# A change to a kernel

A Trainium2 kernel in raw Bass. Each change is traced through the code before it is run; then its result is given, and at the end why.

## The inputs

The reference program's inputs, by name, type and shape:

~~~text
x: int32 [8, 512]
L0_tok_W: float32 [8000, 192]
L0_attn_time_decay: float32 [192]
L0_attn_time_first: float32 [192]
L0_attn_time_mix_k: float32 [1, 1, 192]
L0_attn_time_mix_v: float32 [1, 1, 192]
L0_attn_time_mix_r: float32 [1, 1, 192]
L0_attn_Wk: float32 [192, 192]
L0_attn_Wv: float32 [192, 192]
L0_attn_Wr: float32 [192, 192]
L0_attn_Wo: float32 [192, 192]
L0_ffn_w_router: float32 [4, 192]
L0_ffn_gamma1: float32 [192]
L0_ffn_beta1: float32 [192]
L0_ffn_w1: float32 [1344, 192]
L0_ffn_b1: float32 [1344]
L0_ffn_w2: float32 [384, 960]
L0_ffn_b2: float32 [384]
L1_attn_ln1_w: float32 [192]
L1_attn_ln1_b: float32 [192]
L1_attn_ln2_w: float32 [192]
L1_attn_ln2_b: float32 [192]
L1_attn_in_proj_w: float32 [902, 192]
L1_attn_conv_w: float32 [512, 4]
L1_attn_conv_b: float32 [512]
L1_attn_dt_bias: float32 [6]
L1_attn_A_log: float32 [6]
L1_attn_D_skip: float32 [6]
L1_attn_ssm_norm_w: float32 [384]
L1_attn_out_proj_w: float32 [192, 384]
L1_attn_fc1_w: float32 [768, 192]
L1_attn_fc2_w: float32 [192, 384]
L1_ffn_Wr: float32 [192, 8]
L1_ffn_w1: float32 [8, 192, 768]
L1_ffn_w3: float32 [8, 192, 768]
L1_ffn_w2: float32 [8, 768, 192]
L1_ffn_s1: float32 [192, 768]
L1_ffn_s3: float32 [192, 768]
L1_ffn_s2: float32 [768, 192]
~~~

## The kernel

This version passes the check below. Parts that the changes do not touch are left out, as marked.

~~~python
from contextlib import ExitStack, contextmanager
import concourse.bass as bass
from concourse import mybir
ALU = mybir.AluOpType
ACT = mybir.ActivationFunctionType
F32 = mybir.dt.float32
BF16 = mybir.dt.bfloat16
I32 = mybir.dt.int32
AX_X = mybir.AxisListType.X
P = 128
C = 192
CH = C // 2
# ... lines 13 to 15 left out
J = T // P
# ... lines 17 to 107 left out
class MoeInputs:
    def __init__(self, sb):
# ... lines 110 to 112 left out
        self.w2_mlp = sb("w2_mlp", [P, FC1_TILES, C])
        self.w2_other = sb("w2_other", [P, FC1_TILES, C])
# ... lines 115 to 124 left out
def front_order():
# ... lines 126 to 131 left out
    order = turned(0) + projected("k", 0) + turned(1) + projected("v", 0) + projected("r", 0)
    for p in range(PAIRSEQ):
        order += projected("k", p + 1) + turned(p + 2) + projected("v", p + 1) + projected("r", p + 1) + routed(p - 1)
    return order + routed(PAIRSEQ - 1)
def embed_and_route(kit, a, x1, bands, dealt, moe):
    nc = kit.nc
    R = B * EXPERTS0
    with kit.phase() as ctx:
# ... lines 140 to 151 left out
        kT = sb("kT", [P, 3, T])
# ... lines 153 to 188 left out
        (small_in, w_loaded, rows_ready, folded, zeroed, cleared, var_ready, rstd_ready, xn_ready, w_psum, w_read,
# ... lines 190 to 197 left out
        order = front_order()
        place = {key: n for n, key in enumerate(order)}
# ... lines 200 to 222 left out
        def _(pool):
# ... lines 224 to 229 left out
            def roots(n):
                for i in range(n, n + 2):
                    pool.wait_ge(var_ready, i + 1)
                    ln_rstd(kit, pool, rstd[:, i % 2, :], var_eps[:, i % 2, :]).then_inc(rstd_ready, 1)
# ... lines 234 to 262 left out
        def _(dve):
            normed = [0]
            def norm_pair(p, into):
# ... lines 266 to 268 left out
                for u in range(2):
                    s = 2 * p + u
                    ln_stats(dve, kit.h[:, s * J:(s + 1) * J, :], stats[:, u], mv[:, u], var_eps[:, u], 1e-5)\
                        .then_inc(var_ready, 1)
                for u in range(2):
                    s = 2 * p + u
                    dve.wait_ge(rstd_ready, n + u + 1)
# ... lines 276 to 286 left out
            def exponents(p):
                dve.drain()
                dve.wait_ge(w_read, place[("k", p, 2)] + 1)
                for i in range(3):
                    dve.tensor_tensor_scan(omax[:, i, 1:T + 1], decay[:, i:i + 1].broadcast_to([P, T]), kT[:, i, :],
                                           NEG_HUGE, ALU.add, ALU.max)
                dve.drain()
                dve.tensor_tensor(now[:, :, :], kT[:, :, :], omax[:, :, 0:T], ALU.subtract).then_inc(met, 1)
# ... lines 295 to 435 left out
        def _(pe):
# ... lines 437 to 529 left out
            pe.wait_ge(w_read, len(order))
# ... lines 531 to 540 left out
        def _(act):
            def bank(key):
                act.wait_ge(w_psum, place[key] + 1)
                return ps_w[:, place[key] % BANKS_A, :]
            def turned(p):
                if p > 1:
                    act.wait_ge(w_psum, place[("r", p - 2, 2)] + 1)
                for i in range(3):
                    act.activation(xT[:, p % 2, i, 1:T + 1], bank(("x", p, i)), ACT.Copy).then_inc(w_read, 1)
            def keys(p, i):
                if p > 0:
                    act.wait_ge(met, p)
                act.activation(kT[:, i, :], bank(("k", p, i)), ACT.Copy).then_inc(w_read, 1)
            def values(p, i):
                if p > 1:
                    act.wait_ge(z_ready, p - 1)
                act.activation(vT[:, p % 2, i, :], bank(("v", p, i)), ACT.Copy).then_inc(w_read, 1)
            def gates(p):
                if p > 1:
                    act.wait_ge(z_ready, p - 1)
                for i in range(3):
                    act.activation(gate[:, p % 2, i, :], bank(("r", p, i)), ACT.Sigmoid).then_inc(w_read, 1)
            def exps(p):
                act.wait_ge(gaps_ready, 3 * p + 1)
                act.activation(away[:, :, :], away[:, :, :], ACT.Exp, scale=-1.0).then_inc(exps_ready, 1)
                act.wait_ge(gaps_ready, 3 * p + 2)
                act.activation(fresh[:, :, :], fresh[:, :, :], ACT.Exp).then_inc(exps_ready, 1)
                act.wait_ge(gaps_ready, 3 * p + 3)
                act.activation(now[:, :, :], now[:, :, :], ACT.Exp).then_inc(exps_ready, 1)
            def inverse(p):
                act.wait_ge(den_ready, p + 1)
                act.activation(fresh[:, :, :], now[:, :, :], ACT.Ln).then_inc(exps_ready, 1)
                act.wait_ge(exps_ready, 5 * p + 4)
                act.activation(fresh[:, :, :], fresh[:, :, :], ACT.Exp, scale=-1.0).then_inc(exps_ready, 1)
            def routed(p):
                for u in range(2):
                    if p > 0:
                        act.wait_ge(logit_psum, 2 * (p - 1) + u + 1)
                    for c in range(2):
                        n = P if c == 0 else C - P
                        act.activation(x1T[0:n, u, c, :], bank(("t", p, u, c))[0:n, :], ACT.Copy).then_inc(w_read, 1)
            turned(0)
            for i in range(3):
                keys(0, i)
            turned(1)
            values(0, 0)
            exps(0)
            values(0, 1)
            values(0, 2)
            gates(0)
            for p in range(PAIRSEQ):
                if p + 1 < PAIRSEQ:
                    for i in range(3):
                        keys(p + 1, i)
                    if p + 2 < PAIRSEQ:
                        turned(p + 2)
                    inverse(p)
                    for i in range(3):
                        values(p + 1, i)
                    gates(p + 1)
                    exps(p + 1)
                else:
                    inverse(p)
                if p > 0:
                    routed(p - 1)
            routed(PAIRSEQ - 1)
            act.wait_ge(shifted, 1)
            act.activation(probs[:, :, :], probs[:, :, :], ACT.Exp).then_inc(exp_ready, 1)
HEADS, HD = 12, C // 12
MLP = 4 * C
FC1_TILES = MLP // P
QSCALE = HD ** -0.5
G3 = HEADS // 4
PAIRS = 6
STACK = PAIRS * HD
QUERY_SLOTS = ((0, 1, 2), (3, 4), (5,))
KEY_SLOTS = ((0, 3, 5), (1, 4), (2,))
STACK_LOADS = 2 * PAIRS
LIVE_E = 8
NS = HEADS * J
GS = 4 * J
LEAD = GS + 4
BETWEEN = 8
# ... lines 624 to 631 stand in the diff
        prev, here, ahead = t > 0, t < B, t + 1 < B
        if here:
            order += [("mlp", t, m) for m in range(3)]
        if prev:
            order.append(("at", t - 1, 2))
        if here:
            order += [("mlp", t, m) for m in range(3, 5)]
        if prev:
            order += [("xa", t - 1, c) for c in range(2)]
        if not here:
            order += [("out", t - 1, k) for k in range(2)]
# ... lines 643 to 649 stand in the diff
        out = [("out", t - 1, k) for k in range(2)] if prev else []
        if by_end:
            order += qk[0:2] + out[0:1] + qk[2:3] + [("mx", t, 1), ("at", t, 0)] + out[1:2]
        else:
            order += out[0:1] + qk + [("mx", t, 1)] + out[1:2] + [("at", t, 0)]
        order.append(("mx", t, 2))
        if ahead:
            order += [("v", t + 1, j) for j in range(3)]
        order.append(("at", t, 1))
        if ahead:
            order += [("v", t + 1, 3), ("mx", t + 1, 0)]
    return order
def read_by_act(key):
    return key[0] in ("y", "mlp", "xa")
def moe_attention_ffn(kit, a, x1, bands, moe, ssm, spread):
    nc = kit.nc
    with kit.phase() as ctx:
        sb, ps = tile_maker(nc, ctx), psum_maker(nc, ctx)
        gamma, beta, w1, w2_mlp, w2_att, b2 = moe.gamma, moe.beta, moe.w1, moe.w2_mlp, moe.w2_att, moe.b2
        stats, mv, var_eps, rstd, y = moe.stats, moe.mv, moe.var_eps, moe.rstd, moe.y
        yT = sb("yT", [CH + 1, 2, T])
        parts = sb("parts", [P, G3, 3, T], BF16)
        rest = sb("rest", [P, T])
        qT = sb("qT", [STACK + 1, HEADS, T], BF16)
        kT = sb("c_kT", [STACK + 1, HEADS, T], BF16)
        v = sb("v", [P, 2, J, HEADS, 32])
        row_max = sb("row_max", [P, HEADS, J])
        neg_max = sb("neg_max", [P, HEADS, J])
        max_rows = sb("max_rows", [4 * J, G3, P], BF16)
        mlp = sb("mlp", [P, 2, FC1_TILES, T])
        e = sb("e", [P, LIVE_E, T])
        att = sb("att", [P, 2, T])
        rden = sb("rden", [P, J, 4])
        xa = sb("xa", [P, J, C])
        xaT = sb("xaT", [CH, 2, T])
        o = sb("o", [P, J, C])
        ps_w = ps("c_ps_w", [P, BANKS, T])
# ... lines 687 to 695 stand in the diff
        parts_out = [kit.sem(f"c_parts_out{g}") for g in range(G3)]
        stack_in = [kit.sem(f"c_stack_in{g}") for g in range(G3)]
        order = work_order()
        place = {key: n for n, key in enumerate(order)}
        filled = {key: sum(k[0] != "out" for k in order[:n + 1]) for n, key in enumerate(order)}
        ended = work_order(by_end=True)
        by_act = {key: sum(map(read_by_act, ended[:n + 1])) for n, key in enumerate(ended)}
        by_dve = {key: n + 1 - by_act[key] for n, key in enumerate(ended)}
        block = ctx.enter_context(nc.Block())
        def bank(key):
            return ps_w[:, place[key] % BANKS, :]
        def reads(key):
            return (w_by_act, by_act[key]) if read_by_act(key) else (w_by_dve, by_dve[key])
        @block.sync
        def _(sp):
            loads = ssm.loads(a)
            for dst, src in loads:
                sp.dma_start(dst, src).then_inc(next_in, 16)
            def parts_to_scratch(t, g):
                sp.wait_ge(qk_split, t * G3 + g + 1)
                if t > 0:
                    sp.wait_ge(stack_in[g], t * STACK_LOADS * 16)
                sp.dma_start(spread[g], parts[:, g, :, :]).then_inc(parts_out[g], 16)
            def stacks_from_scratch(t, g):
                heads, q_at, k_at = slice(4 * g, 4 * g + 4), spread[g, 0:P // 2], spread[g, P // 2:P]
                sp.wait_ge(parts_out[g], t * 16 + 16)
                if t > 0:
                    sp.wait_ge(s_psum, (t - 1) * NS + (g + 1) * GS)
                for s in range(3):
                    for at in QUERY_SLOTS[s]:
                        sp.dma_start(qT[at * HD:(at + 1) * HD, heads, :],
                                     q_at[:, s, :].rearrange("(i d) n -> d i n", d=HD)).then_inc(stack_in[g], 16)
                    for at in KEY_SLOTS[s]:
                        sp.dma_start(kT[at * HD:(at + 1) * HD, heads, :],
                                     k_at[:, s, :].rearrange("(i d) n -> d i n", d=HD)).then_inc(stack_in[g], 16)
            def maxima_to_queries(t, g):
                sp.wait_ge(mxT_ready, t * G3 + g + 1)
                sp.dma_start(qT[STACK:STACK + 1, 4 * g:4 * g + 4, :], max_rows[:, g, :]).then_inc(max_placed[g], 16)
            parts_to_scratch(0, 0)
            parts_to_scratch(0, 1)
            stacks_from_scratch(0, 0)
            parts_to_scratch(0, 2)
            stacks_from_scratch(0, 1)
            stacks_from_scratch(0, 2)
            maxima_to_queries(0, 0)
            for t in range(B):
                ahead = t + 1 < B
                if ahead:
                    for g in range(2):
                        parts_to_scratch(t + 1, g)
                maxima_to_queries(t, 1)
                if ahead:
                    parts_to_scratch(t + 1, 2)
                    stacks_from_scratch(t + 1, 0)
                maxima_to_queries(t, 2)
                if ahead:
                    stacks_from_scratch(t + 1, 1)
                    maxima_to_queries(t + 1, 0)
                    stacks_from_scratch(t + 1, 2)
            sp.wait_ge(next_in, 16 * len(loads))
        @block.gpsimd
        def _(pool):
            def finish_y(t):
                blocks = slice(t * J, (t + 1) * J)
                if t > 0:
                    pool.wait_ge(var_ready, t)
                    ln_rstd(kit, pool, rstd[:, :], var_eps[:, :]).then_inc(rstd_ready, 1)
                    pool.wait_ge(yn_ready, t)
                    pool.tensor_tensor(y[:, :, 0:C], y[:, :, 0:C], gamma[:, :].unsqueeze(1).broadcast_to([P, J, C]), ALU.mult)
                    pool.drain()
                    pool.tensor_tensor(y[:, :, 0:C], y[:, :, 0:C], beta[:, :].unsqueeze(1).broadcast_to([P, J, C]), ALU.add)
                    pool.drain()
                for n, (lo, hi) in enumerate(BANDS):
                    pool.tensor_tensor(y[:, :, lo:hi], y[:, :, lo:hi], bc(bands[:, 0, blocks, n], hi - lo), ALU.mult)
                pool.tensor_copy(y[:, :, C], bands[:, 0, blocks, 0]).then_inc(y_ready, 1)
            def finish_h(t):
                blocks = slice(t * J, (t + 1) * J)
                pool.tensor_tensor(kit.h[:, blocks, :], kit.h[:, blocks, :], x1[:, blocks, :], ALU.add)
                pool.wait_ge(o_read, 2 * t + 2)
                for n, (lo, hi) in enumerate(BANDS):
                    pool.tensor_tensor(o[:, :, lo:hi], o[:, :, lo:hi], bc(bands[:, 1, blocks, n], hi - lo), ALU.mult)
# ... lines 777 to 782 stand in the diff
                    finish_y(t + 2)
                if t > 0:
                    finish_h(t - 1)
            finish_h(B - 1)
        @block.vector
        def _(dve):
            def norm_stats(t):
                blocks = slice(t * J, (t + 1) * J)
                dve.drain()
                ln_stats(dve, x1[:, blocks, :], stats, mv, var_eps, 1e-6).then_inc(var_ready, 1)
            def norm_apply(t):
                blocks = slice(t * J, (t + 1) * J)
                dve.wait_ge(rstd_ready, t)
                dve.wait_ge(w_psum, filled["y", t - 1, 1])
                ln_apply(dve, y[:, :, 0:C], x1[:, blocks, :], mv, rstd).then_inc(yn_ready, 1)
            def split_high(t, g):
                key = ("qk", t, g)
                qk, hml = bank(key), parts[:, g]
                dve.wait_ge(w_psum, filled[key])
                if t > 0:
                    dve.wait_ge(parts_out[g], t * 16)
                dve.tensor_copy(hml[:, 0, :], qk)
                dve.drain()
                dve.tensor_tensor(rest[:, :], qk, hml[:, 0, :], ALU.subtract).then_inc(w_by_dve, 1)
            def split_low(g):
                hml = parts[:, g]
                dve.drain()
                dve.tensor_copy(hml[:, 1, :], rest[:, :])
                dve.drain()
                dve.tensor_tensor(hml[:, 2, :], rest[:, :], hml[:, 1, :], ALU.subtract).then_inc(qk_split, 1)
            def v_copy(t, j):
                key = ("v", t, j)
                dve.wait_ge(w_psum, filled[key])
                dve.tensor_copy(v[:, t % 2, j, :, 0:HD], bank(key)[:, 0:C].rearrange("p (h d) -> p h d", h=HEADS))\
                   .then_inc(w_by_dve, 1)
            def row_maximum(t, n):
                dve.wait_ge(m_psum, t * NS + n + 1)
                dve.tensor_reduce(row_max[:, n // J, n % J:n % J + 1], ps_m[:, n % 2, :], AX_X, ALU.max)\
                   .then_inc(m_read, 1)
            def negate_maxima(g):
                dve.drain()
                dve.tensor_scalar(neg_max[:, 4 * g:4 * g + 4, :], row_max[:, 4 * g:4 * g + 4, :], -1.0, None,
                                  ALU.mult).then_inc(mx_ready, 1)
            def place_maxima(t, g):
                key = ("mx", t, g)
                dve.wait_ge(w_psum, filled[key])
                if t > 0:
                    dve.wait_ge(max_placed[g], t * 16)
                dve.tensor_copy(max_rows[:, g, :], bank(key)[0:4 * J, 0:P]).then_inc(w_by_dve, 1)
                dve.drain()
                dve.sem_inc(mxT_ready, 1)
            def over_sum(t, g):
                key = ("at", t, g)
                got = bank(key).rearrange("p (j i d) -> p j i d", j=J, i=4)
                dve.drain()
                dve.wait_ge(w_psum, filled[key])
                dve.reciprocal(rden[:, :, :], got[:, :, :, HD])
                dve.drain()
                for i in range(4):
                    last = dve.tensor_tensor(xa[:, :, (4 * g + i) * HD:(4 * g + i + 1) * HD], got[:, :, i, 0:HD],
                                             bc(rden[:, :, i], HD), ALU.mult)
                last.then_inc(w_by_dve, 1)
            def o_copy(t, k):
                key = ("out", t, k)
                dve.wait_ge(out_psum, 2 * t + k + 1)
                if t > 0 and k == 0:
                    dve.wait_ge(h_done, t)
                dve.tensor_tensor(o[:, 2 * k:2 * k + 2, :], bank(key).rearrange("p (m n) -> p m n", m=2)[:, :, 0:C],
                                  b2[:, 0:1, :].broadcast_to([P, 2, C]), ALU.add).then_inc(w_by_dve, 1)
                dve.drain()
                dve.sem_inc(o_read, 1)
            def between(t):
                for n in range(LEAD, LEAD + BETWEEN):
                    if n == LEAD + 2:
                        over_sum(t - 1, 2)
                    row_maximum(t, n)
# ... lines 859 to 865 stand in the diff
                            row_maximum(t + 1, to - NS)
                        if to == 2 * GS - 1:
                            negate_maxima(1)
                        if to == 3 * GS - 1:
                            negate_maxima(2)
                        if to == 4 * GS - 1 and ahead:
                            negate_maxima(0)
                    if ahead and n in (4, 7, 11):
                        split_high(t + 1, (4, 7, 11).index(n))
                    if ahead and n in (5, 9, 13):
                        split_low((5, 9, 13).index(n))
                    if prev and n == 8:
                        o_copy(t - 1, 0)
                    if n == 12:
                        place_maxima(t, 1)
                    if t + 2 < B and n == 19:
                        norm_stats(t + 2)
                    if n == 22:
                        over_sum(t, 0)
                    if prev and n == 25:
                        o_copy(t - 1, 1)
                    if n == 27:
                        place_maxima(t, 2)
                    if t + 2 < B and n == 30:
                        norm_apply(t + 2)
                    if ahead and n in (33, 35, 37):
                        v_copy(t + 1, (n - 33) // 2)
                    if n == 39:
                        over_sum(t, 1)
                    if ahead and n == 41:
                        v_copy(t + 1, 3)
# ... lines 897 to 917 stand in the diff
                turn(t)
            over_sum(B - 1, 2)
            for k in range(2):
                o_copy(B - 1, k)
        @block.tensor
        def _(pe):
            def free(key):
                if place[key] >= BANKS:
                    pe.wait_ge(*reads(order[place[key] - BANKS]))
            def y_transpose(t, c):
                key = ("y", t, c)
                pe.wait_ge(y_ready, t + 1)
                free(key)
                for j in range(J):
                    last = pe.transpose(bank(key)[0:CH + c, j * P:(j + 1) * P], y[:, j, c * CH:(c + 1) * CH + c],
                                        kit.ident[:, :])
                last.then_inc(w_psum, 1)
            def qk(t, g):
                key, here = ("qk", t, g), slice(MLP + g * P, MLP + (g + 1) * P)
                if g == 0:
                    pe.wait_ge(*reads(("y", t, 1)))
                free(key)
                for c in range(2):
                    last = pe.matmul(bank(key), w1[0:CH + c, c, here], yT[0:CH + c, c, :], start=c == 0, stop=c == 1)
                last.then_inc(w_psum, 1)
            def values(t, j):
                key = ("v", t, j)
                free(key)
                for c in range(2):
                    last = pe.matmul(bank(key)[:, 0:C], yT[0:CH + c, c, j * P:(j + 1) * P],
                                     w1[0:CH + c, c, MLP + 2 * C:], start=c == 0, stop=c == 1)
                last.then_inc(w_psum, 1)
            def mlp_tile(t, m):
                key = ("mlp", t, m)
                free(key)
                for c in range(2):
                    last = pe.matmul(bank(key), w1[0:CH + c, c, m * P:(m + 1) * P], yT[0:CH + c, c, :],
                                     start=c == 0, stop=c == 1)
                last.then_inc(w_psum, 1)
            def maxima(t, n):
                h, j = n // J, n % J
                if n % GS == 0:
                    pe.wait_ge(stack_in[n // GS], (t + 1) * STACK_LOADS * 16)
                if t * NS + n >= 2:
                    pe.wait_ge(m_read, t * NS + n - 1)
                pe.matmul(ps_m[:, n % 2, :], qT[0:STACK, h, j * P:(j + 1) * P], kT[0:STACK, h, :],
                          start=True, stop=True).then_inc(m_psum, 1)
            def max_transpose(t, g):
                key = ("mx", t, g)
                pe.wait_ge(mx_ready, t * G3 + g + 1)
                free(key)
                pe.transpose(bank(key)[0:4 * J, 0:P], neg_max[:, 4 * g:4 * g + 4, :], kit.ident[:, :])\
                  .then_inc(w_psum, 1)
            def scores(t, n):
                g, kc, h = n // GS, n // 4 % J, n // GS * 4 + n % 4
                if t * NS + n >= 2:
                    pe.wait_ge(e_ready, t * NS + n - 1)
                if n % GS == 0:
                    pe.wait_ge(max_placed[g], t * 16 + 16)
                pe.matmul(ps_s[:, n % 2, :], kT[:, h, kc * P:(kc + 1) * P], qT[:, h, :],
                          start=True, stop=True).then_inc(s_psum, 1)
            def weigh(t, grp):
                g, kc = grp // J, grp % J
                if grp == 0:
                    pe.wait_ge(*reads(("v", t, 3)))
                pe.wait_ge(e_ready, t * NS + 4 * grp + 4)
                if kc == 0 and t * G3 + g > 0:
                    pe.wait_ge(a_read, t * G3 + g)
                for i in range(4):
                    last = pe.matmul(ps_a[32 * i:32 * i + 32, :], v[:, t % 2, kc, 4 * g + i, :],
                                     e[:, (4 * grp + i) % LIVE_E, :], start=kc == 0, stop=kc == J - 1,
                                     tile_position=(0, 32 * i))
                last.then_inc(av_done, 1)
            def att_transpose(t, g):
                key, u = ("at", t, g), (t * G3 + g) % 2
                pe.wait_ge(a_read, t * G3 + g + 1)
                free(key)
                for j in range(J):
                    last = pe.transpose(bank(key)[:, j * P:(j + 1) * P], att[:, u, j * P:(j + 1) * P], kit.ident[:, :])
                last.then_inc(w_psum, 1)
            def xa_transpose(t, c):
                key = ("xa", t, c)
                pe.wait_ge(*reads(("at", t, 2)))
                free(key)
                for j in range(J):
                    last = pe.transpose(bank(key)[0:CH, j * P:(j + 1) * P], xa[:, j, c * CH:(c + 1) * CH],
                                        kit.ident[:, :])
                last.then_inc(w_psum, 1)
            def out_part(t, k, part):
                key, r = ("out", t, k), part // 2
                j = 2 * k + r
                if part == 0:
                    pe.wait_ge(*reads(("xa", t, 1)))
                    free(key)
                out_j = bank(key)[:, r * 256:r * 256 + C]
                if part % 2 == 0:
                    for m in range(4):
                        pe.matmul(out_j, mlp[:, t % 2, m, j * P:(j + 1) * P], w2_mlp[:, m, :], start=m == 0, stop=False)
                    return
                for m in range(4, FC1_TILES):
                    pe.matmul(out_j, mlp[:, t % 2, m, j * P:(j + 1) * P], w2_mlp[:, m, :], start=False, stop=False)
                for c in range(2):
                    last = pe.matmul(out_j, xaT[:, c, j * P:(j + 1) * P], w2_att[:, c, 0, :], start=False, stop=c == 1)
                if r == 1:
                    last.then_inc(out_psum, 1)
            def between(t):
                first = iter(range(LEAD, LEAD + BETWEEN))
                def row_maxima(count):
                    for _ in range(count):
                        maxima(t, next(first))
                mlp_tile(t, 0)
                weigh(t - 1, G3 * J - 1)
                mlp_tile(t, 1)
                row_maxima(2)
                mlp_tile(t, 2)
                att_transpose(t - 1, 2)
                row_maxima(1)
                mlp_tile(t, 3)
                row_maxima(1)
                mlp_tile(t, 4)
                row_maxima(1)
                xa_transpose(t - 1, 0)
                xa_transpose(t - 1, 1)
                row_maxima(1)
                mlp_tile(t, 5)
                row_maxima(2)
            def turn(t):
# ... lines 1045 to 1051 stand in the diff
                            maxima(t + 1, to - NS)
                    if n % 4 == 1 and n > 4:
                        weigh(t, n // 4 - 1)
                    if ahead and n < 2:
                        y_transpose(t + 1, n)
                    if prev and n in (2, 4, 5, 7):
                        out_part(t - 1, 0, (2, 4, 5, 7).index(n))
                    if ahead and n in (3, 6, 10):
                        qk(t + 1, n // 3 - 1)
                    if n == 11:
                        max_transpose(t, 1)
                    if prev and n in (18, 20, 21, 24):
                        out_part(t - 1, 1, (18, 20, 21, 24).index(n))
                    if n == 22:
                        att_transpose(t, 0)
                    if n == 26:
                        max_transpose(t, 2)
                    if ahead and n in (33, 35, 37):
                        values(t + 1, (n - 33) // 2)
                    if n == 39:
                        att_transpose(t, 1)
                    if ahead and n == 41:
                        values(t + 1, 3)
                    if ahead and n == 45:
                        max_transpose(t + 1, 0)
            for c in range(2):
# ... lines 1078 to 1091 stand in the diff
                turn(t)
            weigh(B - 1, G3 * J - 1)
            att_transpose(B - 1, 2)
            for c in range(2):
                xa_transpose(B - 1, c)
            for k in range(2):
                for part in range(4):
                    out_part(B - 1, k, part)
        @block.scalar
        def _(act):
            def y_copy(t, c):
                key = ("y", t, c)
                act.wait_ge(w_psum, filled[key])
                act.activation(yT[0:CH + c, c, :], bank(key)[0:CH + c, :], ACT.Copy).then_inc(w_by_act, 1)
            def hidden(t, m):
                key = ("mlp", t, m)
                act.wait_ge(w_psum, filled[key])
                act.activation(mlp[:, t % 2, m, :], bank(key), ACT.Gelu).then_inc(w_by_act, 1)
            def xa_copy(t, c):
                key = ("xa", t, c)
                act.wait_ge(w_psum, filled[key])
                act.activation(xaT[:, c, :], bank(key)[0:CH, :], ACT.Copy).then_inc(w_by_act, 1)
            def att_copy(t, g):
                act.wait_ge(av_done, t * G3 * J + J * g + J)
                if t * G3 + g >= 2:
                    t2, g2 = divmod(t * G3 + g - 2, G3)
                    act.wait_ge(w_psum, filled["at", t2, g2])
                act.activation(att[:, (t * G3 + g) % 2, :], ps_a[:, :], ACT.Copy).then_inc(a_read, 1)
            def exponent(t, n):
                act.wait_ge(s_psum, t * NS + n + 1)
                if n % 4 == 0 and t * G3 * J + n // 4 >= 2:
                    act.wait_ge(av_done, t * G3 * J + n // 4 - 1)
                act.activation(e[:, n % LIVE_E, :], ps_s[:, n % 2, :], ACT.Exp, scale=QSCALE).then_inc(e_ready, 1)
            def between(t):
                hidden(t, 0)
                if t > 0:
                    att_copy(t - 1, 2)
                for m in range(1, 5):
                    hidden(t, m)
                if t > 0:
                    xa_copy(t - 1, 0)
                    xa_copy(t - 1, 1)
                hidden(t, 5)
            def turn(t):
                ahead = t + 1 < B
                for n in range(NS):
                    exponent(t, n)
                    if ahead and n < 2:
                        y_copy(t + 1, n)
                    if n in (18, 34):
                        att_copy(t, n // 16 - 1)
            for c in range(2):
                y_copy(0, c)
            for t in range(B):
                between(t)
                turn(t)
            att_copy(B - 1, 2)
            for c in range(2):
                xa_copy(B - 1, c)
DI = 2 * C
NH, HP = 6, DI // 6
DS = 64
TAPS = 4
ZW = DI + NH
KD = DI // P
LOWEST_LOG = -1e30
def rows_of(ps_pair):
    return ps_pair[:, :, :].rearrange("p k (m n) -> p (k m) n", m=2)
XORDER = (3, 0, 1, 2)
SHARES = 5
def ssm_order():
    order = []
    for t in range(-1, B):
        last, first = t >= 0, t + 1 < B
        u = t + 1
        def end(*keys):
            if last:
                order.extend((k, t, i) for k, i in keys)
        def begin(*keys):
            if first:
                order.extend((k, u, i) for k, i in keys)
        end(("new", 0), ("new", 1), ("new", 2))
        if t < 0:
            order.extend(("y", 0, c) for c in range(2))
# ... lines 1176 to 1187 left out
        if t + 2 < B:
            order.extend(("y", t + 2, c) for c in range(2))
        end(("o", 0), ("o", 1))
    return order
# ... lines 1192 to 1205 left out
def state_space_block(kit, a, ssm):
    nc = kit.nc
    with kit.phase() as ctx:
# ... lines 1209 to 1271 left out
        (loaded, made, sel_ready, tables, a_exp, w_scaled, w_psum, y_psum, c_moved, v1_ready, r1_ready, y_ready, abs_ready, e_ready, u_ready,
# ... lines 1273 to 1280 left out
        order = ssm_order()
        place = {key: n for n, key in enumerate(order)}
# ... lines 1283 to 1340 left out
        def _(dve):
# ... lines 1342 to 1351 left out
            def apply_1(t):
# ... lines 1353 to 1355 left out
                for dst, k in ((y, 1), (xm[:, t % 2], 0)):
# ... lines 1357 to 1359 left out
                    if k == 1:
                        last.then_inc(y_ready, 1)
# ... lines 1362 to 1558 left out
        def _(pe):
            def free(key):
                n = place[key]
                if n >= SHARES:
                    k, t, i = order[n - SHARES]
# ... lines 1564 to 1566 left out
            def turn_rows(k, t, c):
                key = (k, t, c)
                src = y if k == "y" else y2
                if c == 0:
                    pe.wait_ge(y_ready if k == "y" else y2_ready, t + 1)
# ... lines 1572 to 1914 left out
def experts_tower(kit, a, dealt, out, out_rows):
    nc = kit.nc
    with kit.phase() as ctx:
# ... lines 1918 to 1936 left out
        order = sb("order", [P, E8])
# ... lines 1938 to 1946 left out
        same = sb("same", [P, P])
        before = sb("before", [P, P])
# ... lines 1949 to 1985 left out
        wr_in, s_in, var_ready, rstd_ready, xn_ready, dup_ready, xT_psum, xT_ready, logit_psum = kit.sems(
# ... lines 1987 to 2027 left out
        def _(pool):
            def root(s):
                pool.wait_ge(var_ready, s + 1)
                past(pool, xn_ready, s - 1)
                ln_rstd(kit, pool, rstd[:, s % 2, :], var_eps[:, s % 2, :]).then_inc(rstd_ready, 1)
            root(0)
            pool.memset(hotT[:, :], 0.0).then_inc(made, 1)
            for e in range(E8):
                pool.memset(order[:, e:e + 1], float(E8 - e))
# ... lines 2037 to 2100 left out
        def _(dve):
            def norm_stats(s):
                dve.drain()
                ln_stats(dve, kit.h[:, s * J:(s + 1) * J, :], stats[:, s % 2], mv[:, s % 2], var_eps[:, s % 2], 1e-5)\
                    .then_inc(var_ready, 1)
            def norm_apply(s):
                dve.wait_ge(rstd_ready, s + 1)
# ... lines 2108 to 2150 left out
            def best(k, p):
# ... lines 2152 to 2155 left out
                dve.tensor_tensor(mark8[:, :, :], mark8[:, :, :], order[:, :].unsqueeze(1).broadcast_to(V), ALU.mult)
# ... lines 2157 to 2566 left out
def lay_out(i):
# ... lines 2568 to 2578 left out
        both = np.concatenate([w[..., P:C, :], u[..., P:C, :]], axis=-2)
# ... lines 2580 to 2583 left out
    w1[:, :, MLP:MLP + 2 * C] = w1[:, :, MLP:MLP + 2 * C].reshape(CH + 1, 2, 2, G3, 4 * HD).swapaxes(2, 3)\
# ... lines 2585 to 2587 left out
    return {
# ... lines 2589 to 2600 left out
        "w2_mlp": w2[0:MLP].reshape(FC1_TILES, P, 2, C).transpose(1, 0, 2, 3),
# ... lines 2602 to 2633 left out
~~~

## The check

Each version is built for the chip and then run in the instruction-level simulator with its race detector on. The run must end, and the outputs must be finite and agree with the reference within bounds. A version can fail by a data race, a semaphore race, a deadlock, NaN or inf, wrong values, a read of memory that it has not written, or a refusal by the build. The simulator fills memory that was never written with NaN and refuses most reads of bytes that still belong to an earlier tile.

## Change 1, to the kernel above

~~~diff
--- before.py
+++ after.py
@@ -624,8 +624,12 @@
 NO_MAXIMA = (4, 7, 11, 19, 22, 27, 30, 39)
 assert len(NO_MAXIMA) == BETWEEN
 BANKS = 3
-def maxima_of(n):
-    return [] if n in NO_MAXIMA else [LEAD + BETWEEN + n - sum(m < n for m in NO_MAXIMA)]
+FIRST = GS + 2
+def maxima_of(t, n):
+    def done(m):
+        usual = LEAD + BETWEEN + sum(k not in NO_MAXIMA for k in range(m + 1))
+        return usual if t > 0 else min(usual, FIRST + 2 * (m + 1))
+    return range(done(n - 1), done(n))
 def work_order(by_end=False):
     order = [("y", 0, c) for c in range(2)] + [("qk", 0, g) for g in range(G3)]
     for t in range(B + 1):
@@ -643,7 +647,7 @@
             continue
         order.append(("mlp", t, 5))
         if not prev:
-            order += [("v", t, j) for j in range(J)] + [("mx", t, 0)]
+            order += [("mx", t, 0)] + [("v", t, j) for j in range(J)]
         if ahead:
             order += [("y", t + 1, c) for c in range(2)]
         qk = [("qk", t + 1, g) for g in range(G3)] if ahead else []
@@ -687,9 +691,9 @@
         ps_a = ps("c_ps_a", [P, T])
         ps_m = ps("c_ps_m", [P, 2, T])
         ps_s = ps("c_ps_s", [P, 2, T])
-        (next_in, var_ready, rstd_ready, yn_ready, y_ready, qk_split, w_psum, w_by_act,
+        (next_in, ones_ready, var_ready, rstd_ready, yn_ready, y_ready, qk_split, w_psum, w_by_act,
          w_by_dve, m_psum, m_read, mx_ready, mxT_ready, s_psum, e_ready, av_done, a_read, out_psum, o_read, h_done) = kit.sems(
-            "c_next_in c_var_ready c_rstd_ready c_yn_ready c_y_ready c_qk_split c_w_psum "
+            "c_next_in c_ones_ready c_var_ready c_rstd_ready c_yn_ready c_y_ready c_qk_split c_w_psum "
             "c_w_by_act c_w_by_dve c_m_psum c_m_read c_mx_ready c_mxT_ready c_s_psum c_e_ready c_av_done c_a_read "
             "c_out_psum c_o_read c_h_done")
         max_placed = [kit.sem(f"c_max_placed{g}") for g in range(G3)]
@@ -777,6 +781,11 @@
                 pool.drain()
                 pool.tensor_tensor(kit.h[:, blocks, :], kit.h[:, blocks, :], o[:, :, :], ALU.add).then_inc(h_done, 1)
             finish_y(0)
+            pool.wait_ge(y_ready, 1)
+            pool.memset(kT[STACK:STACK + 1, :, :], 1.0).then_inc(ones_ready, 1)
+            pool.wait_ge(ones_ready, 1)
+            pool.memset(v[:, :, :, :, HD:HD + 1].rearrange("p u j h d -> p (u j) h d"), 1.0).then_inc(ones_ready, 1)
+            pool.memset(v[:, :, :, :, HD + 1:32].rearrange("p u j h d -> p (u j) h d"), 0.0).then_inc(ones_ready, 1)
             finish_y(1)
             for t in range(B):
                 if t + 2 < B:
@@ -859,7 +868,7 @@
             def turn(t):
                 prev, ahead = t > 0, t + 1 < B
                 for n in range(NS):
-                    for to in maxima_of(n):
+                    for to in maxima_of(t, n):
                         if to < NS:
                             row_maximum(t, to)
                         elif ahead:
@@ -897,21 +906,17 @@
                     if ahead and n == 45:
                         place_maxima(t + 1, 0)
             norm_stats(1)
-            dve.memset(v[:, :, :, :, HD:HD + 1].rearrange("p u j h d -> p (u j) h d"), 1.0)
-            dve.memset(v[:, :, :, :, HD + 1:32].rearrange("p u j h d -> p (u j) h d"), 0.0)
-            dve.memset(kT[STACK:STACK + 1, :, :], 1.0)
             for g in range(G3):
                 split_high(0, g)
                 split_low(g)
             norm_apply(1)
-            for j in range(J):
-                v_copy(0, j)
-            for n in range(LEAD + BETWEEN):
+            for n in range(FIRST):
                 row_maximum(0, n)
                 if n == GS - 1:
                     negate_maxima(0)
-                if n == GS + 1:
-                    place_maxima(0, 0)
+            place_maxima(0, 0)
+            for j in range(J):
+                v_copy(0, j)
             for t in range(B):
                 if t > 0:
                     between(t)
@@ -1045,7 +1050,7 @@
                 prev, ahead = t > 0, t + 1 < B
                 for n in range(NS):
                     scores(t, n)
-                    for to in maxima_of(n):
+                    for to in maxima_of(t, n):
                         if to < NS:
                             maxima(t, to)
                         elif ahead:
@@ -1078,14 +1083,16 @@
                 y_transpose(0, c)
             for g in range(G3):
                 qk(0, g)
-            for m in range(FC1_TILES):
+            for m in range(2):
                 mlp_tile(0, m)
+            for n in range(FIRST):
+                if n % 4 == 0 and n < GS:
+                    mlp_tile(0, 2 + n // 4)
+                maxima(0, n)
+            max_transpose(0, 0)
+            pe.wait_ge(ones_ready, 3)
             for j in range(J):
                 values(0, j)
-            for n in range(LEAD + BETWEEN):
-                maxima(0, n)
-                if n == GS + 1:
-                    max_transpose(0, 0)
             for t in range(B):
                 if t > 0:
                     between(t)
~~~

### Trace

1. The hunks, in order.
 - `maxima_of(t, n)` becomes a range and gains `FIRST = GS + 2` = 18. It schedules `ps_m` and `row_max`.
 - `work_order`: `("mx", 0, 0)` moves ahead of the four `("v", 0, j)`. This touches `ps_w` banks and `w_psum`/`w_by_*` counts.
 - A new semaphore `ones_ready`.
 - Pool: three memsets (kT row 96, v column 16, v columns 17 to 31), with waits.
 - Vector `turn`: new call form.
 - Vector prologue: memsets removed, 18 row maxima, `place_maxima`, then `v_copy`.
 - Tensor `turn`: new call form.
 - Tensor prologue: `mlp` tiles interleaved with maxima, `max_transpose`, the `ones_ready` wait, then values.

2. Constants. HD = 16, STACK = 96. The split of `v` into `range(3)` plus index 3 gives J = 4, so GS = 16, NS = 48, LEAD = 20, LEAD + BETWEEN = 28.

3. Does `maxima_of` cover every row once? For t > 0, `done(n-1)` = 28 + n − (skips below n), and the range has one entry unless n is in `NO_MAXIMA`. That is the old list. For t = 0, `done(-1)` = min(28, 18) = 18, matching the 18 of the prologue.
 - n = 0 gives 18, 19; n = 3 gives 24, 25; n = 4 gives 26, 27 (usual is 32); n = 6 gives 30, 31.
 - n = 7: `done(6)` = min(34, 32) = 32 and `done(7)` = min(34, 34) = 34, so 32, 33.
 - n = 8: min(35, 36) = 35, so 34 alone.
 - n = 47: 28 + 40 = 68 = NS + LEAD, which is what `between(1)` continues from.
 No gap and no repeat; the schedules meet at n = 7.

4. Do group events still come in time at t = 0? `negate_maxima(1)` fires at to = 31, now n = 6 instead of n = 3. The tensor side transposes at n = 11 (`mx_ready` ≥ 2) and the vector side places at n = 12, both later. `negate_maxima(2)` at to = 47 and `negate_maxima(0)` at to = 63 lie past n = 7 and keep their turns.

5. Does the tensor issue order match `order`? Places at t = 0: y 0, 1; qk 2 to 4; mlp 5 to 10; mx 11; v 12 to 15; y of t = 1 at 16, 17. The tensor prologue issues y, qk, mlp 0 and 1, then mlp 2, 3, 4, 5 at n = 0, 4, 8, 12, then mx, then v. All six tiles appear, and in order, so `filled` (mx = 12, v0 = 13) names the right increment. The Trainium skill's tensor-engine page states that matmuls start and complete in program order.

6. Do the readers' counts match? Vector increments of `w_by_dve`: three `split_high`, then `place_maxima` (4), then `v_copy` (5 to 8). `by_dve` from the new list gives mx = 4 and v3 = 8. Scalar reads y 1, 2 and mlp 3 to 8, unchanged. The counts agree.

7. Bank reuse with BANKS = 3: mlp2 (7) waits for qk2 (4); mx (11) waits for mlp3 (8); v2 (14) waits for mx (11), `w_by_dve` ≥ 4, met by `place_maxima`, which comes before `v_copy` and needs only w_psum 12. v3 (15) waits for v0 (12), `w_by_dve` ≥ 5, and `v_copy(0, 0)` needs only w_psum 13. y of t = 1 (16) waits for v1. No cycle.

8. Can the interleaved maxima hang? `maxima(0, 0)` waits for `stack_in[0]`, which comes from sync after `split_low`, before which vector waits on nothing later on tensor. `norm_apply(1)` waits for `rstd_ready` ≥ 1 from pool's `finish_y(1)`; pool first waits for `y_ready` ≥ 1, its own increment, and `ones_ready` ≥ 1, its own memset. `maxima(0, 16)` needs `stack_in[1]`, sent in sync's prologue. `max_transpose(0, 0)` needs `mx_ready` 1, given after row 15. In the turn, `maxima(0, 18)` needs m_read 17, met in the prologue; `maxima(0, 20)` at n = 1 needs 19, given by row 18 at vector n = 0; `maxima(0, 33)` at n = 7 needs 32, given by row 31 at n = 6. `maxima(0, 32)` needs `stack_in[2]`, also in sync's prologue. At n = 4 and 7 vector runs rows before `split_high`, and `qk(1, 0)` and `qk(1, 1)` were issued at n = 3 and 6. Everything drains.

9. `ones_ready` as a semaphore. Only pool increments it: 1, then a wait for 1, then 2 and 3. The wait for 1 precedes the other increments, so only the first can meet it. Tensor's wait for 3 needs the whole total, so completion order of the last two does not matter. The names in tuple and string line up second of the list in both.

10. Who reads the memset bytes, and are they ordered? kT row 96 is read by `scores` via `kT[:, h, ...]`; `maxima` reads `kT[0:STACK]` only. Tensor's `pe.wait_ge(ones_ready, 3)` stands before `values(0, 0)`, hence before every `scores`. v columns 16 to 31 are read by `weigh`, later on that same queue. Both halves `u` are filled, so no NaN remains.

11. Does dropping the memsets from vector lose an order with other writers? Stack DMAs write kT partitions 0 to 95, disjoint from 96. `v_copy(0, j)` writes columns 0 to 15, disjoint, and is in any case behind `filled["v", 0, j]`, which follows tensor's wait. Removed blocks carried no waits. `split_high` after `norm_stats(1)` touches `parts` and `rest`, not `stats` or `mv`; `norm_apply` reaches `mv` through `rstd_ready`.

12. Legality on pool: memset into SBUF, start partition 96, the same access patterns as before. The GPSIMD page lists memset as a common operation and forbids only PSUM. The consecutive memsets write different bytes and read none, so the warning about cores not being a barrier does not bite.

13. Overwrites with maxima issued later: `stacks_from_scratch(1, g)` waits for s_psum 16, 32, 48. Scores 31 follows maxima 16 to 31 (n ≤ 6) in tensor order, scores 15 follows 0 to 15, and scores 47 follows 32 to 47. No query or key is replaced early. `max_rows` and `neg_max` keep their waits.

14. Forecast: no fault met. The riskiest new access is pool's unguarded write of kT row 96 and of the v padding beside other writers and tensor reads; `pe.wait_ge(ones_ready, 3)` closes it. The version is expected to pass.

Verdict before the run: it passes the check (chance of passing: 90 in 100).

### Result

The version passed the check. It also gave the right result on a Trainium2 chip.

## Why change 1 passed

A near version failed with a data race:

~~~text
RaceCondition: Serialization hazard (Pool instruction with Q7 core 6 writing SBUF partitions 96-111 then Pool instruction with Q7 core 0 writing SBUF partitions 96-111): the earlier instruction is Pool instruction #70 and engine Pool is only synchronized with Pool instructions through #65 when the current instruction issues; two Q7 cores both reading, or both writing, the same 16 SBUF partitions at the same time can corrupt data and hang the Pool engine (seen on trn2 hardware). Make the Pool engine wait for the earlier instruction's completion before it issues the current one.
Earlier instruction:
[cut]
~~~

From that version to this one:

~~~diff
--- before.py
+++ after.py
@@ -782,5 +782,7 @@
                 pool.tensor_tensor(kit.h[:, blocks, :], kit.h[:, blocks, :], o[:, :, :], ALU.add).then_inc(h_done, 1)
             finish_y(0)
+            pool.wait_ge(y_ready, 1)
             pool.memset(kT[STACK:STACK + 1, :, :], 1.0).then_inc(ones_ready, 1)
+            pool.wait_ge(ones_ready, 1)
             pool.memset(v[:, :, :, :, HD:HD + 1].rearrange("p u j h d -> p (u j) h d"), 1.0).then_inc(ones_ready, 1)
             pool.memset(v[:, :, :, :, HD + 1:32].rearrange("p u j h d -> p (u j) h d"), 0.0).then_inc(ones_ready, 1)
~~~

The easiest place to break was between Pool's own instructions. In a Pool instruction the Q7 cores are counted from the operand's start partition. `pool.memset(kT[STACK:STACK + 1, :, :], 1.0)` starts at partition 96, so core 0 writes there. `finish_y(0)` and the `v` memsets start at partition 0, so core 6 owns 96 to 111.

The rule comes from the message: two cores writing the same 16 partitions at once can corrupt data and hang Pool, and differing bytes do not help. The GPSIMD page of the Trainium skill adds that consecutive Pool instructions are no barrier between cores.

`pool.wait_ge(y_ready, 1)` holds the `kT` memset until the last instruction of `finish_y(0)` is complete. `pool.wait_ge(ones_ready, 1)` holds the first `v` memset until the `kT` memset is complete. After that every Pool operand in the prologue starts at partition 0 again.

The near version lacks both waits. Its message reports core 6, then core 0, on 96-111: likely an instruction of `finish_y(0)` (#70) followed by the `kT` memset. The reverse pair, which the second wait closes, is not in the printed message, and no run of a version lacking only that wait is shown.

The trace in hindsight. The pass was forecast, but the decisive danger was dismissed.

Step 12 is false: "The consecutive memsets write different bytes and read none, so the warning about cores not being a barrier does not bite." The message shows a hazard between two writes, on partitions 96-111, by cores 6 and 0; the two waits prevent it.

Step 14 is false in "unguarded write of kT row 96": `pool.wait_ge(y_ready, 1)` stands before it. The tensor wait it credits orders the readers and `v_copy`, not Pool's own instructions.

Step 8 quoted both waits, but only as possible deadlocks.

The recounted numbers hold: 18 prologue rows, ranges meeting at n = 7, end at 68, mx at place 11 with `w_by_dve` 4, v3 at 8. The run settles the bank, deadlock and `ones_ready` doubts in the simulator.

To carry over. When memsets move to Pool, compare the start partitions of neighbouring Pool operands: where they differ and the ranges share 16-partition groups, look for a wait on the earlier instruction's completion, even if the bytes differ.
